# Four PSUM banks for the last block's column and chunk units, and an earlier start for the layer 2 activation, in the DLRM tower's phase C

A Trainium2 kernel in raw Bass, reviewed for correctness before it was run.

## The reference

~~~python
import numpy as np
import jax
import jax.numpy as jnp
def _softmax(x, axis=-1):
    return jax.nn.softmax(x, axis=axis)
def _gelu(x):
    return jax.nn.gelu(x, approximate=True)
def _silu(x):
    return jax.nn.silu(x)
def _sigmoid(x):
    return jax.nn.sigmoid(x)
def _layernorm(x, axis=-1, eps=1e-05):
    m = jnp.mean(x, axis=axis, keepdims=True)
    v = jnp.var(x, axis=axis, keepdims=True)
    return (x - m) / jnp.sqrt(v + eps)
def _scatter_add(tgt, idx, src, axis=0):
    return tgt.at[idx].add(src)
def _segment_sum(src, seg, n):
    return jax.ops.segment_sum(src, seg, n)
kernel_name = 'mk_dlrm_tower_d1_rec_r8_5d1e10'
def setup_inputs(seed: int=0):
    np.random.seed(seed)
    _w = jnp.asarray
    def _rec_inputs():
        import jax
        import jax.numpy as jnp
        _tk = jax.random.key(seed)
        ids = jnp.stack([jax.random.randint(jax.random.fold_in(_tk, 200 + f), (2048,), 0, v, jnp.int32) for f, v in enumerate([12500, 1250, 12500, 1250, 125000, 12500, 1000, 1000, 1000, 1000, 1000, 12500, 1000, 12500, 12500, 12500, 1000, 1250, 1250, 1250, 12500, 1000, 1000, 1250, 1250, 1000])], axis=1)
        tbl_0 = 0.05 * jax.random.normal(jax.random.fold_in(_tk, 500 + 0), (12500, 128), jnp.float32)
        tbl_1 = 0.05 * jax.random.normal(jax.random.fold_in(_tk, 500 + 1), (1250, 128), jnp.float32)
        tbl_2 = 0.05 * jax.random.normal(jax.random.fold_in(_tk, 500 + 2), (12500, 128), jnp.float32)
        tbl_3 = 0.05 * jax.random.normal(jax.random.fold_in(_tk, 500 + 3), (1250, 128), jnp.float32)
        tbl_4 = 0.05 * jax.random.normal(jax.random.fold_in(_tk, 500 + 4), (125000, 128), jnp.float32)
        tbl_5 = 0.05 * jax.random.normal(jax.random.fold_in(_tk, 500 + 5), (12500, 128), jnp.float32)
        tbl_6 = 0.05 * jax.random.normal(jax.random.fold_in(_tk, 500 + 6), (1000, 128), jnp.float32)
        tbl_7 = 0.05 * jax.random.normal(jax.random.fold_in(_tk, 500 + 7), (1000, 128), jnp.float32)
        tbl_8 = 0.05 * jax.random.normal(jax.random.fold_in(_tk, 500 + 8), (1000, 128), jnp.float32)
        tbl_9 = 0.05 * jax.random.normal(jax.random.fold_in(_tk, 500 + 9), (1000, 128), jnp.float32)
        tbl_10 = 0.05 * jax.random.normal(jax.random.fold_in(_tk, 500 + 10), (1000, 128), jnp.float32)
        tbl_11 = 0.05 * jax.random.normal(jax.random.fold_in(_tk, 500 + 11), (12500, 128), jnp.float32)
        tbl_12 = 0.05 * jax.random.normal(jax.random.fold_in(_tk, 500 + 12), (1000, 128), jnp.float32)
        tbl_13 = 0.05 * jax.random.normal(jax.random.fold_in(_tk, 500 + 13), (12500, 128), jnp.float32)
        tbl_14 = 0.05 * jax.random.normal(jax.random.fold_in(_tk, 500 + 14), (12500, 128), jnp.float32)
        tbl_15 = 0.05 * jax.random.normal(jax.random.fold_in(_tk, 500 + 15), (12500, 128), jnp.float32)
        tbl_16 = 0.05 * jax.random.normal(jax.random.fold_in(_tk, 500 + 16), (1000, 128), jnp.float32)
        tbl_17 = 0.05 * jax.random.normal(jax.random.fold_in(_tk, 500 + 17), (1250, 128), jnp.float32)
        tbl_18 = 0.05 * jax.random.normal(jax.random.fold_in(_tk, 500 + 18), (1250, 128), jnp.float32)
        tbl_19 = 0.05 * jax.random.normal(jax.random.fold_in(_tk, 500 + 19), (1250, 128), jnp.float32)
        tbl_20 = 0.05 * jax.random.normal(jax.random.fold_in(_tk, 500 + 20), (12500, 128), jnp.float32)
        tbl_21 = 0.05 * jax.random.normal(jax.random.fold_in(_tk, 500 + 21), (1000, 128), jnp.float32)
        tbl_22 = 0.05 * jax.random.normal(jax.random.fold_in(_tk, 500 + 22), (1000, 128), jnp.float32)
        tbl_23 = 0.05 * jax.random.normal(jax.random.fold_in(_tk, 500 + 23), (1250, 128), jnp.float32)
        tbl_24 = 0.05 * jax.random.normal(jax.random.fold_in(_tk, 500 + 24), (1250, 128), jnp.float32)
        tbl_25 = 0.05 * jax.random.normal(jax.random.fold_in(_tk, 500 + 25), (1000, 128), jnp.float32)
        _rk = jax.random.fold_in(_tk, 7)
        r_bottom_output = -0.000520686 + 1.00062 * jax.random.normal(jax.random.fold_in(_rk, 101), (2048, 128), jnp.float32)
        W_top1 = 0.0456912 * jax.random.normal(jax.random.fold_in(_tk, 801), (479, 512), jnp.float32)
        W_top2 = 0.0441942 * jax.random.normal(jax.random.fold_in(_tk, 802), (512, 256), jnp.float32)
        W_top3 = 0.0625 * jax.random.normal(jax.random.fold_in(_tk, 803), (256, 1), jnp.float32)
        b_top1 = jnp.zeros((512,), jnp.float32)
        b_top2 = jnp.zeros((256,), jnp.float32)
        return (r_bottom_output, ids, tbl_0, tbl_1, tbl_2, tbl_3, tbl_4, tbl_5, tbl_6, tbl_7, tbl_8, tbl_9, tbl_10, tbl_11, tbl_12, tbl_13, tbl_14, tbl_15, tbl_16, tbl_17, tbl_18, tbl_19, tbl_20, tbl_21, tbl_22, tbl_23, tbl_24, tbl_25, W_top1, b_top1, W_top2, b_top2, W_top3)
    r_bottom_output, ids, tbl_0, tbl_1, tbl_2, tbl_3, tbl_4, tbl_5, tbl_6, tbl_7, tbl_8, tbl_9, tbl_10, tbl_11, tbl_12, tbl_13, tbl_14, tbl_15, tbl_16, tbl_17, tbl_18, tbl_19, tbl_20, tbl_21, tbl_22, tbl_23, tbl_24, tbl_25, W_top1, b_top1, W_top2, b_top2, W_top3 = _rec_inputs()
    def _L0_rec_setup():
        import jax, jax.numpy as jnp
        import numpy as np
        NUM_FEATURES = 27
        _TRIU_I, _TRIU_J = np.triu_indices(NUM_FEATURES, k=1)
        key = jax.random.key(seed)
        k1, k2 = jax.random.split(key)
        bottom_output = jax.random.normal(k1, (2048, 128), dtype=jnp.float32)
        embeddings = jax.random.normal(k2, (2048, 26, 128), dtype=jnp.float32)
        return {'bottom_output': bottom_output, 'embeddings': embeddings}
    _L0_rec_all = _L0_rec_setup()
    _L0_rec_in = {k: v for k, v in _L0_rec_all.items() if k in ()}
    del _L0_rec_all
    return {'r_bottom_output': r_bottom_output, 'ids': ids, 'tbl_0': tbl_0, 'tbl_1': tbl_1, 'tbl_2': tbl_2, 'tbl_3': tbl_3, 'tbl_4': tbl_4, 'tbl_5': tbl_5, 'tbl_6': tbl_6, 'tbl_7': tbl_7, 'tbl_8': tbl_8, 'tbl_9': tbl_9, 'tbl_10': tbl_10, 'tbl_11': tbl_11, 'tbl_12': tbl_12, 'tbl_13': tbl_13, 'tbl_14': tbl_14, 'tbl_15': tbl_15, 'tbl_16': tbl_16, 'tbl_17': tbl_17, 'tbl_18': tbl_18, 'tbl_19': tbl_19, 'tbl_20': tbl_20, 'tbl_21': tbl_21, 'tbl_22': tbl_22, 'tbl_23': tbl_23, 'tbl_24': tbl_24, 'tbl_25': tbl_25, 'W_top1': W_top1, 'b_top1': b_top1, 'W_top2': W_top2, 'b_top2': b_top2, 'W_top3': W_top3}
def reference(r_bottom_output, ids, tbl_0, tbl_1, tbl_2, tbl_3, tbl_4, tbl_5, tbl_6, tbl_7, tbl_8, tbl_9, tbl_10, tbl_11, tbl_12, tbl_13, tbl_14, tbl_15, tbl_16, tbl_17, tbl_18, tbl_19, tbl_20, tbl_21, tbl_22, tbl_23, tbl_24, tbl_25, W_top1, b_top1, W_top2, b_top2, W_top3):
    import jax
    import jax.numpy as jnp
    def _L0_rec_ref(bottom_output, embeddings):
        import jax, jax.numpy as jnp
        import numpy as np
        NUM_FEATURES = 27
        _TRIU_I, _TRIU_J = np.triu_indices(NUM_FEATURES, k=1)
        all_emb = jnp.concatenate([bottom_output[:, None, :], embeddings], axis=1)
        gram = jnp.einsum('bfd,bgd->bfg', all_emb, all_emb)
        return gram[:, _TRIU_I, _TRIU_J]
    e = jnp.stack([tbl_0[ids[:, 0]], tbl_1[ids[:, 1]], tbl_2[ids[:, 2]], tbl_3[ids[:, 3]], tbl_4[ids[:, 4]], tbl_5[ids[:, 5]], tbl_6[ids[:, 6]], tbl_7[ids[:, 7]], tbl_8[ids[:, 8]], tbl_9[ids[:, 9]], tbl_10[ids[:, 10]], tbl_11[ids[:, 11]], tbl_12[ids[:, 12]], tbl_13[ids[:, 13]], tbl_14[ids[:, 14]], tbl_15[ids[:, 15]], tbl_16[ids[:, 16]], tbl_17[ids[:, 17]], tbl_18[ids[:, 18]], tbl_19[ids[:, 19]], tbl_20[ids[:, 20]], tbl_21[ids[:, 21]], tbl_22[ids[:, 22]], tbl_23[ids[:, 23]], tbl_24[ids[:, 24]], tbl_25[ids[:, 25]]], axis=1)
    z = _L0_rec_ref(r_bottom_output, e)
    z = z.reshape(z.shape[0], -1)
    h = jnp.concatenate([z, r_bottom_output], axis=1)
    h = jnp.maximum(h @ W_top1 + b_top1, 0.0)
    h = jnp.maximum(h @ W_top2 + b_top2, 0.0)
    y = h @ W_top3
    return y
_drawn_inputs = setup_inputs
def setup_inputs(seed=0):
    import zlib
    import numpy as np
    out = dict(_drawn_inputs(seed))
    spreads = {'b_top1': (0.0, 0.1), 'b_top2': (0.0, 0.1)}
    factors = {}
    for name, (base, spread) in spreads.items():
        noise = np.random.default_rng([zlib.crc32(name.encode()), seed]).standard_normal(out[name].shape)
        drawn = base * np.exp(spread * noise) if base else spread * noise
        out[name] = jnp.asarray(drawn.astype(out[name].dtype))
    for name, factor in factors.items():
        out[name] = (out[name] * factor).astype(out[name].dtype)
    return out
~~~

## The kernel before

This version passed the check below.

~~~python
import concourse.bass as bass
from concourse import mybir
from contextlib import ExitStack
TABLES = 26
F = TABLES + 1
D = 128
BATCH = 2048
N1, N2 = 512, 256
S, J = 4, 64
BLOCK = S * J
BLOCKS = BATCH // BLOCK
HALVES = BLOCK // 128
GM = S * F
GW = F - 1
ONEHOT = [6, 7, 8, 9, 10, 12]
RAW = 3
VP, VK = 125, 8
BUFFER = [0, 1, 2, 3, 0, 1, 2, 3, 2]
ROWS = [(0, 1), (2, 3), (4, 5), (11, 13), (14, 15), (17, 18), (16, 21), (19, 20), (22, 23), (24, 25)]
NO, NR = len(ONEHOT), len(ROWS)
EXTRA = 6
SHARED = 8
SHARED_TABLE = NO + 2
BY_ONEHOT = ONEHOT + list(ROWS[EXTRA]) + [ROWS[SHARED][0]]
GROUPS = [(g, 3) for g in range(1, 25, 3)] + [(25, 2)]
def group_columns():
    at, out = 0, []
    for g, n in GROUPS:
        out.append(at)
        at += n * (g + n - 1)
    return out, at
GROUP_AT, ZUSED = group_columns()
ZC = 3
ZW = ZC * 128
A_UNITS = [[("onehot", n) for n in range(NO // 2)],
           [("rows", p) for p in range(7)] + [("bottom", 0)] + [("rows", p) for p in range(7, NR)]]
NA = [len(units) for units in A_UNITS]
C_UNITS = [("columns", q) for q in range(9)] + [("chunk", c) for c in range(ZC)] + \
          [("layer1", 0), ("layer1", 1), ("layer2", 0), ("layer3", 0)]
NC = len(C_UNITS) // 2
NHI = ZC + 4
GSETS = 8
STEPS = [("rows", 0), ("onehot", 0), ("C", 0), ("C", 1), ("rows", 1), ("C", 2), ("C", 3), ("onehot", (1, 0, 4)),
         ("C", 4), ("C", 5), ("onehot", (1, 4, 8)), ("C", 6), ("C", 7), ("rows", 2), ("onehot", (2, 0, 4)), ("C", 8),
         ("rows", 3), ("onehot", (2, 4, 8)), ("C", 9), ("rows", 4), ("C", 10), ("onehot", 3), ("C", 11), ("rows", 5),
         ("C", 12), ("rows", 6), ("C", 13), ("bottom", 0), ("onehot", 4), ("C", 14), ("rows", 7), ("onehot", (5, 0, 4)),
         ("rows", 8), ("onehot", (5, 4, 8)), ("rows", 9), ("C", 15)] + [("B", k) for k in range(GSETS)]
FIRST_STEPS = [("onehot", 0), ("rows", 0), ("onehot", 1), ("rows", 1), ("onehot", 2), ("rows", 2), ("onehot", 3),
               ("rows", 3), ("onehot", 4), ("rows", 4), ("onehot", 5), ("rows", 5), ("rows", EXTRA), ("bottom", 0)] + \
              [("rows", p) for p in range(EXTRA + 1, NR)] + [("B", k) for k in range(GSETS)]
LAST_OF_UNIT = [(1, 4, 8), 3, (5, 4, 8)]
ALL = range(VK)
MAKE = {("C", 0): [(2, 0, range(0, 4))], ("C", 1): [(2, 0, [4, 5])], ("C", 3): [(2, 0, [6, 7])], ("C", 12): [(4, 0, ALL)], ("C", 13): [(5, 0, ALL)],
        ("bottom", 0): [(SHARED_TABLE, 0, ALL)], ("rows", 7): [(3, 1, ALL)], ("C", 15): [(0, 1, ALL)],
        **{("B", k): [(1, 1, [k])] for k in range(GSETS)}}
MADE_AHEAD = (3, 0, 1)
def dlrm_tower(nc, bottom, ids, ids_by_table, tables, w1, b1, w2, b2, w3, identity, vocab, out):
    fp32, fp32r, i32 = mybir.dt.float32, mybir.dt.float32r, mybir.dt.int32
    ALU = mybir.AluOpType
    ACT = mybir.ActivationFunctionType
    ctx = ExitStack()
    with ctx:
        def sb(name, shape, dt=fp32):
            return ctx.enter_context(nc.sbuf_tensor(name, shape, dt))
        def pb(name, shape):
            return ctx.enter_context(nc.psum_tensor(name, shape, fp32))
        def sem(name):
            return ctx.enter_context(nc.semaphore(name))
        idx = [sb(f"idx{i}", [128, HALVES, TABLES], i32) for i in range(2)]
        rows = sb("rows", [128, NR, 2, HALVES, D])
        bottom_rows = sb("bottom_rows", [128, HALVES, D])
        ids_bc = sb("ids_bc", [128, len(BY_ONEHOT), BLOCK], i32)
        onehot = sb("onehot", [128, max(BUFFER) + 1, VK, BLOCK], fp32r)
        table_hi = sb("table_hi", [128, NO, VK * D], fp32r)
        table_lo = sb("table_lo", [128, NO, VK * D], fp32r)
        vocab_sb = sb("vocab_sb", [128, VK])
        ident = sb("ident", [128, 128])
        XT = sb("XT", [128, J, S, F])
        bottom_hi = sb("bottom_hi", [128, BLOCK], fp32r)
        bottom_lo = sb("bottom_lo", [128, BLOCK], fp32r)
        gram = sb("gram", [GM, J, GW])
        pairs = sb("pairs", [J, S, ZW])
        pairs_hi = sb("pairs_hi", [128, ZC, BLOCK], fp32r)
        pairs_lo = sb("pairs_lo", [128, ZC, BLOCK], fp32r)
        h1_hi = sb("h1_hi", [128, N1 // 128, BLOCK], fp32r)
        h1_lo = sb("h1_lo", [128, N1 // 128, BLOCK], fp32r)
        h2 = sb("h2", [128, N2 // 128, BLOCK])
        h1 = h2
        y = sb("y", [1, 2, BLOCK])
        w1_hi = sb("w1_hi", [128, N1 // 128, N1], fp32r)
        w1_lo = sb("w1_lo", [128, N1 // 128, N1], fp32r)
        w2_hi = sb("w2_hi", [128, N1 // 128, N2], fp32r)
        w2_lo = sb("w2_lo", [128, N1 // 128, N2], fp32r)
        w3_sb = sb("w3_sb", [128, N2 // 128])
        b1_sb = sb("b1_sb", [128, N1 // 128])
        b2_sb = sb("b2_sb", [128, N2 // 128])
        with nc.sbuf_tensor("raw", [128, RAW, VK * D], fp32) as raw:
            pass
        shared = sb("shared", [128, 2, VK * D], fp32r)
        psA = [pb(f"psA{i}", [128, 512]) for i in range(2)]
        psG = [pb(f"psG{i}", [128, 2, 512]) for i in range(2)]
        psC = [pb(f"psC{i}", [128, 512]) for i in range(2)]
        idx_ready = [sem(f"idx_ready{i}") for i in range(2)]
        rows_ready = [sem(f"rows_ready{p}") for p in range(NR)]
        bottom_ready = sem("bottom_ready")
        bottom_split = sem("bottom_split")
        ids_ready = [sem(f"ids_ready{i}") for i in range(len(BY_ONEHOT))]
        onehot_made = [sem(f"onehot_made{t}") for t in range(len(BY_ONEHOT))]
        onehot_used = [sem(f"onehot_used{t}") for t in range(NO)]
        raw_ready = [sem(f"raw_ready{i}") for i in range(RAW)]
        hi_made = sem("hi_made")
        raw_split = sem("raw_split")
        consts_ready = sem("consts_ready")
        vocab_ready = sem("vocab_ready")
        weights_ready = sem("weights_ready")
        pads_set = sem("pads_set")
        a_full = [sem(f"a_full{i}") for i in range(2)]
        a_done = [sem(f"a_done{i}") for i in range(2)]
        g_full = sem("g_full")
        g_part = [sem(f"g_part_{e}") for e in ("vector", "scalar")]
        g_done = [sem(f"g_done{e}") for e in ("vector", "scalar")]
        c_full = [sem(f"c_full{i}") for i in range(2)]
        c_hi_made = sem("c_hi_made")
        h1_split = sem("h1_split")
        c_done = [sem(f"c_done{i}") for i in range(2)]
        out_done = [sem(f"out_done{i}") for i in range(2)]
        XT_by_feature = XT[:, :, :, :].rearrange("p j s f -> p f s j")
        def xt_views(kind, n):
            if kind == "bottom":
                return XT_by_feature[:, 0:1, :, :], psA[1][:, 0:BLOCK].rearrange("p (f s j) -> p f s j", s=S, j=J)
            a, b = ROWS[n] if kind == "rows" else ONEHOT[2 * n:2 * n + 2]
            src = psA[kind == "rows"][:, 0:2 * BLOCK].rearrange("p (f s j) -> p f s j", s=S, j=J)
            return XT_by_feature[:, a + 1:b + 2:b - a, :, :], src
        def a_count(bank, unit, m):
            return m * NA[bank] + (A_UNITS[bank].index(unit) + 1)
        def as_register(engine, count):
            return count if isinstance(count, int) else engine.to_reg(count)
        def table_parts(t):
            if t < NO:
                return table_hi[0:VP, t, :], table_lo[0:VP, t, :]
            if t == SHARED_TABLE:
                return [shared[0:VP, i, :] for i in (0, 1)]
            at = 2 * (t - NO)
            return [w[0:VP, at:at + 2, :].rearrange("p t n -> p (t n)") for w in (w1_hi, w1_lo)]
        def two_d(w):
            return w.rearrange("p t n -> p (t n)")
        w1_pieces = w1.rearrange("(i t p) n -> i p t n", i=2, p=128)
        PIECES = [(*table_parts(t), VP) for t in range(NO + 2)] + [(two_d(w2_hi[:, :, :]), two_d(w2_lo[:, :, :]), 128)] + \
                 [(two_d(w1_hi[:, i:i + 2, :]), two_d(w1_lo[:, i:i + 2, :]), 128) for i in (0, 2)] + \
                 [(*table_parts(SHARED_TABLE), VP)]
        assert (len(PIECES) - 1) % RAW == RAW - 1
        block = ctx.enter_context(nc.Block())
        @block.sync
        def _(sp):
            def load_idx(m, at, parity):
                sp.dma_start(idx[parity][:, :, :], ids[bass.ds(at, BLOCK), :].rearrange(
                    "(h p) f -> p h f", p=128)).then_inc(idx_ready[parity], 16)
            def load_bottom(at):
                sp.dma_start(bottom_rows[:, :, :], bottom[bass.ds(at, BLOCK), :].rearrange(
                    "(h p) d -> p h d", p=128)).then_inc(bottom_ready, 16)
            def load_ids(i, at):
                sp.dma_start(ids_bc[:, i, :], ids_by_table[BY_ONEHOT[i]:BY_ONEHOT[i] + 1, bass.ds(at, BLOCK)]
                             .partition_broadcast(128)).then_inc(ids_ready[i], 16)
            def load_piece(n):
                if n >= RAW:
                    sp.wait_ge(raw_split, n - RAW + 1)
                if n < NO + 2 or n == len(PIECES) - 1:
                    src = tables[BY_ONEHOT[min(n, SHARED_TABLE)]].rearrange("(p k) d -> p (k d)", k=VK)
                    sp.dma_start(raw[0:112, n % RAW, :], src[0:112, :]).then_inc(raw_ready[n % RAW], 16)
                    sp.dma_start(raw[112:VP, n % RAW, :], src[112:VP, :]).then_inc(raw_ready[n % RAW], 16)
                else:
                    src = w1_pieces[n - NO - 3] if n > NO + 2 else w2.rearrange("(t p) n -> p t n", p=128)
                    sp.dma_start(raw[:, n % RAW, :].rearrange("p (t n) -> p t n", t=src.shape[1]),
                                 src).then_inc(raw_ready[n % RAW], 32)
            load_idx(0, 0, 0)
            load_piece(0)
            sp.dma_start(vocab_sb[0:VP, :], vocab).then_inc(vocab_ready, 16)
            load_ids(0, 0)
            load_ids(1, 0)
            load_piece(1)
            sp.dma_start(ident[:, :], identity).then_inc(consts_ready, 16)
            load_piece(2)
            for i in range(2, NO + 2):
                load_ids(i, 0)
            load_idx(1, BLOCK, 1)
            load_bottom(0)
            for n in range(RAW, NO + 2):
                load_piece(n)
            for i in (2,) + MADE_AHEAD:
                sp.wait_ge(onehot_made[i], 1)
                load_ids(i, BLOCK)
            load_ids(SHARED_TABLE, BLOCK)
            for n in range(NO + 2, len(PIECES)):
                load_piece(n)
            sp.dma_start(w3_sb[:, :], w3).then_inc(weights_ready, 16)
            sp.dma_start(b1_sb[:, :], b1).then_inc(weights_ready, 16)
            sp.dma_start(b2_sb[:, :], b2).then_inc(weights_ready, 16)
            def store_y(m, parity):
                sp.wait_ge(c_done[1], (m + 1) * NC)
                sp.dma_start(out[bass.ds(m * BLOCK, BLOCK), :].rearrange("b o -> o b"),
                             y[:, parity, :]).then_inc(out_done[parity], 16)
            def refill(m, i, odd, running=True, more=2):
                for t in (2, 4, 5)[not running:]:
                    sp.wait_ge(onehot_made[t], m + 1)
                    load_ids(t, (m + 1) * BLOCK)
                sp.wait_ge(a_full[1], a_count(1, ("bottom", 0), m))
                load_bottom((m + 1) * BLOCK)
                if odd:
                    sp.wait_ge(onehot_made[SHARED_TABLE], i + 1)
                    load_ids(SHARED_TABLE, (m + 2) * BLOCK)
                if more >= 2:
                    for t in MADE_AHEAD:
                        sp.wait_ge(onehot_made[t], m + 2)
                        load_ids(t, (m + 2) * BLOCK)
                    sp.wait_ge(rows_ready[NR - 1], (m + 1) * 64)
                    load_idx(m + 2, (m + 2) * BLOCK, odd)
                if running:
                    store_y(m - 1, 1 - odd)
            refill(0, 0, 0, running=False)
            refill(1, 0, 1)
            with sp.Fori(1, BLOCKS // 2 - 1) as i:
                refill(i * 2, i, 0)
                refill(i * 2 + 1, i, 1)
            refill(BLOCKS - 2, BLOCKS // 2 - 1, 0, more=1)
            store_y(BLOCKS - 2, 0)
            store_y(BLOCKS - 1, 1)
            for parity in range(2):
                sp.wait_ge(out_done[parity], BLOCKS // 2 * 16)
        @block.gpsimd
        def _(pool):
            def gather_block(m, parity, visit, reuse=True):
                pool.wait_ge(idx_ready[parity], (visit + 1) * 16)
                for p, pair in enumerate(ROWS):
                    if p == EXTRA and not reuse:
                        continue
                    if reuse:
                        count = as_register(pool, a_count(1, ("rows", p), m - 1))
                        pool.wait_ge(idx_ready[parity], 16)
                        pool.wait_ge(a_full[1], count)
                    for n, t in enumerate(pair):
                        if (p, n) == (SHARED, 0) and parity == 1:
                            continue
                        for h in range(HALVES):
                            nc.gpsimd.indirect_dma_start(
                                rows[:, p, n, h, :], None, tables[t],
                                bass.IndirectOffsetOnAxis(ap=idx[parity][:, h, t:t + 1], axis=0),
                            ).then_inc(rows_ready[p], 16)
            gather_block(0, 0, 0, reuse=False)
            gather_block(1, 1, 0)
            with pool.Fori(1, BLOCKS // 2) as i:
                gather_block(i * 2, 0, i)
                gather_block(i * 2 + 1, 1, i)
        @block.tensor
        def _(pe):
            def onehot_products(features, t, slices):
                for k in slices:
                    for q, part in enumerate(table_parts(t)):
                        last = nc.tensor.matmul(features, part[:, k * D:(k + 1) * D], onehot[0:VP, BUFFER[t], k, :],
                                                start=(k == 0 and q == 0), stop=(k == VK - 1 and q == 1))
                return last
            def onehot_table(t, m, first, slices=ALL):
                if 0 in slices:
                    if t % 2 == 0 and not (first and t == 0):
                        pe.wait_ge(a_done[0], a_count(0, ("onehot", t // 2), m) - 1)
                    if first:
                        pe.wait_ge(raw_split, t + 1)
                    pe.wait_ge(onehot_made[t], m + 1)
                last = onehot_products(psA[0][:, t % 2 * BLOCK:(t % 2 + 1) * BLOCK], t, slices)
                if VK - 1 in slices:
                    last.then_inc(a_full[0] if t % 2 == 1 else onehot_used[t], 1)
            def bottom_output(m, first):
                pe.wait_ge(a_done[1], a_count(1, ("bottom", 0), m) - 1)
                if first:
                    pe.wait_ge(consts_ready, 16)
                pe.wait_ge(bottom_ready, (m + 1) * 16)
                for h in range(HALVES):
                    last = nc.tensor.transpose(psA[1][:, h * 128:(h + 1) * 128], bottom_rows[:, h, :], ident[:, :])
                last.then_inc(a_full[1], 1)
            def extra_tables(m):
                pe.wait_ge(a_done[1], a_count(1, ("rows", EXTRA), m) - 1)
                for i, t in enumerate((NO, NO + 1)):
                    pe.wait_ge(raw_split, t + 1)
                    pe.wait_ge(onehot_made[t], 1)
                    last = onehot_products(psA[1][:, i * BLOCK:(i + 1) * BLOCK], t, ALL)
                last.then_inc(a_full[1], 1)
            def gathered_rows(p, m, i, odd, first):
                if not (first and p == 0):
                    pe.wait_ge(a_done[1], a_count(1, ("rows", p), m) - 1)
                if first:
                    pe.wait_ge(consts_ready, 16)
                if p == SHARED and odd:
                    pe.wait_ge(raw_split, len(PIECES))
                    pe.wait_ge(onehot_made[SHARED_TABLE], i + 1)
                    onehot_products(psA[1][:, 0:BLOCK], SHARED_TABLE, ALL)
                if p == EXTRA:
                    pe.wait_ge(rows_ready[p], m * 64)
                elif p == SHARED:
                    pe.wait_ge(rows_ready[p], i * 96 + (96 if odd else 64))
                else:
                    pe.wait_ge(rows_ready[p], (m + 1) * 64)
                for n in range(1 if p == SHARED and odd else 0, 2):
                    for h in range(HALVES):
                        last = nc.tensor.transpose(psA[1][:, (n * HALVES + h) * 128:(n * HALVES + h + 1) * 128],
                                                   rows[:, p, n, h, :], ident[:, :])
                last.then_inc(a_full[1], 1)
            def phase_b(k, m, first):
                if k == 0:
                    for i in range(2):
                        pe.wait_ge(a_done[i], (m + 1) * NA[i])
                if not first or k >= 2:
                    for e in range(2):
                        pe.wait_ge(g_done[e], m * GSETS + k - 1)
                for i in range(8):
                    last = nc.tensor.matmul(psG[k % 2][0:GM, i // 4, (i % 4) * S * GW:(i % 4 + 1) * S * GW],
                                            XT[:, 8 * k + i, :, :].rearrange("p s f -> p (s f)"), XT[:, 8 * k + i, :, 1:F],
                                            start=True, stop=True)
                last.then_inc(g_full, 1)
            def layer(out_rows, w_hi, w_lo, n, features, chunks, ends):
                columns = slice(n * 128, (n + 1) * 128)
                products = [p for t in chunks for hi, lo in [features[t]]
                            for p in ((w_hi[:, t, columns], hi), (w_hi[:, t, columns], lo), (w_lo[:, t, columns], hi))]
                for q, (w, x) in enumerate(products):
                    last = nc.tensor.matmul(out_rows, w, x, start=(ends[0] and q == 0),
                                            stop=(ends[1] and q == len(products) - 1))
                return last
            def phase_c(u, m, first):
                kind, n = C_UNITS[u]
                bank = psC[u % 2]
                bank_free = as_register(pe, m * NC + u // 2)
                if kind == "columns":
                    grams_there = as_register(pe, (m + 1) * GSETS)
                    pe.wait_ge(consts_ready, 16)
                    if n == 0:
                        for i in range(2):
                            pe.wait_ge(g_done[i], grams_there)
                elif kind == "chunk":
                    columns_there = [as_register(pe, m * NC + 5 - i) for i in range(2)]
                    pe.wait_ge(pads_set, 1)
                    if n == 0:
                        for i in range(2):
                            pe.wait_ge(c_done[i], columns_there[i])
                if not first or u >= 2:
                    pe.wait_ge(c_done[u % 2], bank_free)
                if kind == "columns":
                    g0, count = GROUPS[n]
                    for i in range(count):
                        last = nc.tensor.transpose(bank[0:J, i * GM:(i + 1) * GM], gram[:, :, g0 - 1 + i],
                                                   ident[0:GM, 0:GM])
                elif kind == "chunk":
                    for s in range(S):
                        last = nc.tensor.transpose(bank[:, s * J:(s + 1) * J], pairs[:, s, n * 128:(n + 1) * 128],
                                                   ident[0:J, 0:J])
                elif kind == "layer1":
                    if n == 0:
                        pe.wait_ge(bottom_split, m + 1)
                        if first:
                            pe.wait_ge(raw_split, len(PIECES) - 1)
                            pe.wait_ge(weights_ready, 3 * 16)
                    features = [(pairs_hi[:, t, :], pairs_lo[:, t, :]) for t in range(ZC)] + \
                               [(bottom_hi[:, :], bottom_lo[:, :])]
                    chunk_order = (ZC, 0, 1, 2)
                    for i in range(2):
                        for t in chunk_order:
                            if n == 0 and i == 0 and t < ZC:
                                unit = C_UNITS.index(("chunk", t))
                                pe.wait_ge(c_done[unit % 2], m * NC + (unit // 2 + 1))
                            last = layer(bank[:, i * BLOCK:(i + 1) * BLOCK], w1_hi, w1_lo, 2 * n + i, features,
                                         [t], (t == chunk_order[0], t == chunk_order[-1]))
                elif kind == "layer2":
                    features = [(h1_hi[:, t, :], h1_lo[:, t, :]) for t in range(N1 // 128)]
                    for i in range(2):
                        for t in range(N1 // 128):
                            if i == 0 and t % 2 == 0:
                                pe.wait_ge(h1_split, m * 2 + (t // 2 + 1))
                            elif i == 0:
                                pe.wait_ge(c_done[t // 2], m * NC + 7)
                            last = layer(bank[:, i * BLOCK:(i + 1) * BLOCK], w2_hi, w2_lo, i, features,
                                         [t], (t == 0, t == N1 // 128 - 1))
                else:
                    pe.wait_ge(c_done[0], m * NC + 8)
                    for t in range(N2 // 128):
                        last = nc.tensor.matmul(bank[0:1, 0:BLOCK], w3_sb[:, t:t + 1], h2[:, t, :],
                                                start=(t == 0), stop=(t == N2 // 128 - 1))
                last.then_inc(c_full[u % 2], 1)
            def block_steps(m, i, odd, first=False, second=False):
                for step, n in FIRST_STEPS if first else STEPS:
                    if first and (step, n) == ("rows", EXTRA):
                        extra_tables(m)
                    elif step == "onehot":
                        if isinstance(n, tuple):
                            onehot_table(n[0], m, first, range(n[1], n[2]))
                        else:
                            onehot_table(n, m, first)
                    elif step == "rows":
                        gathered_rows(n, m, i, odd, first)
                    elif step == "bottom":
                        bottom_output(m, first)
                    elif step == "B":
                        phase_b(n, m, first)
                    elif not first:
                        phase_c(n, m - 1, second)
            block_steps(0, 0, 0, first=True)
            block_steps(1, 0, 1, second=True)
            with pe.Fori(1, BLOCKS // 2) as i:
                block_steps(i * 2, i, 0)
                block_steps(i * 2 + 1, i, 1)
            for u in range(len(C_UNITS)):
                phase_c(u, BLOCKS - 1, False)
        def gram_views(k, b, s):
            rows_to = F * (s + 1)
            src = psG[k % 2][0:rows_to, b, 0:4 * S * GW].rearrange("p (j s g) -> p j s g", s=S, g=GW)[:, :, s, :]
            return gram[0:rows_to, 8 * k + 4 * b:8 * k + 4 * b + 4, :], src
        def parts(k, s, m):
            return (m * GSETS + k) * (S - 1) + (S - s)
        def pair_views(n):
            g0, count = GROUPS[n]
            width = g0 + count - 1
            src = psC[n % 2][0:J, 0:count * GM].rearrange("p (g s f) -> p g s f", s=S, f=F)[:, :, :, 0:width]
            dst = pairs[:, :, GROUP_AT[n]:GROUP_AT[n] + count * width].rearrange("p s (g f) -> p g s f", g=count)
            return dst, src
        @block.vector
        def _(dve):
            nc.vector.memset(pairs[:, :, ZUSED:], 0.0).then_inc(pads_set, 1)
            def make_onehot(t, m, slices=ALL, first=False, visit=None):
                if 0 in slices:
                    dve.wait_ge(ids_ready[t], (m + 1 if visit is None else visit + 1) * 16)
                if 0 in slices and not (first and t < 4):
                    if t == SHARED_TABLE:
                        dve.wait_ge(onehot_used[2], m + 1)
                    elif t == 2 and not first:
                        dve.wait_ge(a_full[1], a_count(1, ("rows", SHARED), m - 1))
                    elif t == 3 and not first:
                        dve.wait_ge(a_full[0], a_count(0, ("onehot", 1), m - 1))
                    elif t >= 4:
                        if t % 2 == 1:
                            dve.wait_ge(a_full[0], a_count(0, ("onehot", (t - 4) // 2), m))
                        else:
                            dve.wait_ge(onehot_used[t - 4], m + 1)
                    elif t == 0:
                        dve.wait_ge(onehot_used[4], m)
                    else:
                        dve.wait_ge(a_full[0], a_count(0, ("onehot", 2), m - 1))
                for k in slices:
                    last = nc.vector.tensor_scalar(onehot[0:VP, BUFFER[t], k, :], ids_bc[0:VP, t, :],
                                                   vocab_sb[0:VP, k:k + 1], None, ALU.is_equal)
                if VK - 1 in slices:
                    last.then_inc(onehot_made[t], 1)
            def split_piece(n):
                hi, lo, lanes = PIECES[n]
                dve.wait_ge(hi_made, n + 1)
                nc.vector.tensor_tensor(lo, raw[0:lanes, n % RAW, :], hi.bitcast(fp32),
                                        ALU.subtract).then_inc(raw_split, 1)
            def phase_a(n, m):
                dve.wait_ge(a_full[0], a_count(0, ("onehot", n), m))
                dst, src = xt_views("onehot", n)
                nc.vector.tensor_copy(dst, src).then_inc(a_done[0], 1)
            def bottom_output(m):
                dve.wait_ge(a_done[1], a_count(1, ("bottom", 0), m))
                nc.vector.tensor_tensor(bottom_lo[:, :].rearrange("p (s j) -> p s j", s=S),
                                        XT[:, :, :, 0].rearrange("p j s -> p s j"),
                                        bottom_hi[:, :].bitcast(fp32).rearrange("p (s j) -> p s j", s=S),
                                        ALU.subtract).then_inc(bottom_split, 1)
            def phase_b(k, m):
                dve.wait_ge(g_full, m * GSETS + k + 1)
                for s in reversed(range(S)):
                    dst, src = gram_views(k, 0, s)
                    if s < S - 1:
                        dve.wait_ge(g_part[0], parts(k, s + 1, m))
                    nc.vector.tensor_copy(dst, src).then_inc(g_part[0] if s else g_done[0], 1)
            def phase_c(u, m):
                kind, n = C_UNITS[u]
                if kind == "chunk":
                    dve.wait_ge(c_hi_made, m * NHI + n + 1)
                    nc.vector.tensor_tensor(pairs_lo[:, n, :], psC[u % 2][:, 0:BLOCK],
                                            pairs_hi[:, n, :].bitcast(fp32), ALU.subtract).then_inc(c_done[u % 2], 1)
                elif kind == "layer1":
                    for i in range(2):
                        dve.wait_ge(c_hi_made, m * NHI + (ZC + 2 * n + i + 1))
                        nc.vector.tensor_tensor(h1_lo[:, 2 * n + i, :], h1[:, i, :], h1_hi[:, 2 * n + i, :].bitcast(fp32),
                                                ALU.subtract).then_inc(c_done[u % 2] if i else h1_split, 1)
                elif u % 2 == 0:
                    dve.wait_ge(c_full[0], m * NC + u // 2 + 1)
                    if kind == "columns":
                        dst, src = pair_views(n)
                        last = nc.vector.tensor_copy(dst, src)
                    else:
                        for i in range(2):
                            last = nc.vector.tensor_scalar(h2[:, i, :], psC[0][:, i * BLOCK:(i + 1) * BLOCK],
                                                           b2_sb[:, i:i + 1], 0.0, ALU.add, ALU.max)
                    last.then_inc(c_done[0], 1)
            def first_block():
                dve.wait_ge(vocab_ready, 16)
                for t in range(NO + 2):
                    split_piece(t)
                    make_onehot(t, 0, first=True)
                    if t in (2, 4):
                        phase_a((t - 2) // 2, 0)
                phase_a(2, 0)
                split_piece(NO + 2)
                dve.wait_ge(a_full[1], a_count(1, ("rows", EXTRA), 0))
                bottom_output(0)
                make_onehot(3, 1)
                split_piece(NO + 3)
                make_onehot(0, 1)
                split_piece(NO + 4)
                dve.wait_ge(raw_split, len(PIECES) - 1)
                split_piece(NO + 5)
                for k in range(GSETS):
                    make_onehot(1, 1, [k])
                    phase_b(k, 0)
            def block_steps(m, i, odd, second=False, final=False):
                if second:
                    dve.wait_ge(weights_ready, 3 * 16)
                for step, n in STEPS:
                    for t, ahead, slices in MAKE.get((step, n), []):
                        if t == SHARED_TABLE:
                            if odd:
                                make_onehot(t, m, visit=i)
                        elif not (final and ahead):
                            make_onehot(t, m + ahead, slices)
                    if step == "onehot" and n in LAST_OF_UNIT:
                        phase_a(LAST_OF_UNIT.index(n), m)
                    elif step == "bottom":
                        bottom_output(m)
                    elif step == "B":
                        phase_b(n, m)
                    elif step == "C":
                        phase_c(n, m - 1)
            first_block()
            block_steps(1, 0, 1, second=True)
            with dve.Fori(1, BLOCKS // 2 - 1) as i:
                block_steps(i * 2, i, 0)
                block_steps(i * 2 + 1, i, 1)
            block_steps(BLOCKS - 2, BLOCKS // 2 - 1, 0)
            block_steps(BLOCKS - 1, BLOCKS // 2 - 1, 1, final=True)
            for u in range(len(C_UNITS)):
                phase_c(u, BLOCKS - 1)
        @block.scalar
        def _(act):
            def split_piece(n):
                hi, lo, lanes = PIECES[n]
                act.wait_ge(raw_ready[n % RAW], (n // RAW + 1) * 32)
                nc.scalar.copy(hi, raw[0:lanes, n % RAW, :]).then_inc(hi_made, 1)
            def phase_a(kind, n, m):
                act.wait_ge(a_full[1], a_count(1, (kind, n), m))
                if kind == "bottom":
                    nc.scalar.copy(bottom_hi[:, :], psA[1][:, 0:BLOCK])
                dst, src = xt_views(kind, n)
                nc.scalar.copy(dst, src).then_inc(a_done[1], 1)
            def phase_b(k, m):
                act.wait_ge(g_full, m * GSETS + k + 1)
                for s in reversed(range(S)):
                    dst, src = gram_views(k, 1, s)
                    if s < S - 1:
                        act.wait_ge(g_part[1], parts(k, s + 1, m))
                    nc.scalar.copy(dst, src).then_inc(g_part[1] if s else g_done[1], 1)
            def phase_c(u, m, visit, parity):
                kind, n = C_UNITS[u]
                if kind == "chunk":
                    act.wait_ge(c_full[u % 2], m * NC + u // 2 + 1)
                    nc.scalar.copy(pairs_hi[:, n, :], psC[u % 2][:, 0:BLOCK]).then_inc(c_hi_made, 1)
                elif kind == "layer1":
                    act.wait_ge(c_full[u % 2], m * NC + u // 2 + 1)
                    if n == 1:
                        act.wait_ge(c_done[0], m * NC + 7)
                    for i in range(2):
                        for h in (h1[:, i, :], h1_hi[:, 2 * n + i, :]):
                            last = nc.scalar.activation(h, psC[u % 2][:, i * BLOCK:(i + 1) * BLOCK],
                                                        ACT.Relu, bias=b1_sb[:, 2 * n + i:2 * n + i + 1])
                        last.then_inc(c_hi_made, 1)
                elif u % 2 == 1:
                    act.wait_ge(c_full[1], m * NC + u // 2 + 1)
                    if kind == "columns":
                        dst, src = pair_views(n)
                        last = nc.scalar.copy(dst, src)
                    else:
                        if not (isinstance(visit, int) and visit == 0):
                            act.wait_ge(out_done[parity], visit * 16)
                        last = nc.scalar.copy(y[:, parity, :], psC[1][0:1, 0:BLOCK])
                    last.then_inc(c_done[1], 1)
            def block_steps(m, i, odd, first=False, second=False):
                if second:
                    act.wait_ge(weights_ready, 3 * 16)
                if first:
                    for n in range(4):
                        split_piece(n)
                SPLIT_HERE = [("rows", 1), ("rows", 2), ("rows", 3), ("rows", 4), ("rows", EXTRA),
                              ("rows", EXTRA + 2), ("rows", EXTRA + 3), ("B", 0)]
                for step, n in FIRST_STEPS if first else STEPS:
                    if first and (step, n) in SPLIT_HERE:
                        if n == 0:
                            act.wait_ge(raw_split, len(PIECES) - 2)
                        split_piece(4 + SPLIT_HERE.index((step, n)))
                    if step in ("rows", "bottom"):
                        phase_a(step, n, m)
                    elif step == "B":
                        phase_b(n, m)
                    elif step == "C" and not first:
                        phase_c(n, m - 1, i if odd else i - 1, 1 - odd)
            block_steps(0, 0, 0, first=True)
            block_steps(1, 0, 1, second=True)
            block_steps(2, 1, 0)
            block_steps(3, 1, 1)
            with act.Fori(2, BLOCKS // 2) as i:
                block_steps(i * 2, i, 0)
                block_steps(i * 2 + 1, i, 1)
            for u in range(len(C_UNITS)):
                phase_c(u, BLOCKS - 1, BLOCKS // 2 - 1, 1)
def w1_rows():
    rows = [-1] * ZW
    for (g0, count), at in zip(GROUPS, GROUP_AT):
        width = g0 + count - 1
        for i in range(count):
            for f in range(g0 + i):
                rows[at + i * width + f] = f * F - f * (f + 1) // 2 + (g0 + i - f - 1)
    pairs = F * (F - 1) // 2
    return rows + list(range(pairs, pairs + D))
def kernel(**inputs):
    import numpy as np
    import concourse.bacc as bacc
    from concourse.bass_utils import run_bass_kernel_spmd as run
    nc = bacc.Bacc("TRN2", target_bir_lowering=False, num_devices=1)
    src = np.array(w1_rows())
    w1 = np.zeros((ZW + D, N1), inputs["W_top1"].dtype)
    w1[src >= 0] = np.asarray(inputs["W_top1"])[src[src >= 0]]
    arrays = {
        "bottom": inputs["r_bottom_output"],
        "ids": inputs["ids"],
        "ids_by_table": np.asarray(inputs["ids"]).T,
        **{f"tbl_{t}": inputs[f"tbl_{t}"] for t in range(TABLES)},
        "w1": w1,
        "b1": np.asarray(inputs["b_top1"]).reshape(N1 // 128, 128).T,
        "w2": inputs["W_top2"],
        "b2": np.asarray(inputs["b_top2"]).reshape(N2 // 128, 128).T,
        "w3": np.asarray(inputs["W_top3"]).reshape(N2 // 128, 128).T,
        "identity": np.eye(128, dtype=np.float32),
        "vocab": np.arange(VP * VK, dtype=np.float32).reshape(VP, VK),
    }
    arrays = {f"in_{k}": np.ascontiguousarray(a) for k, a in arrays.items()}
    aps = {k[3:]: nc.dram_tensor(k, a.shape, mybir.dt.from_np(a.dtype), kind="ExternalInput").ap()
           for k, a in arrays.items()}
    out = nc.dram_tensor("out_y", (BATCH, 1), mybir.dt.float32, kind="ExternalOutput").ap()
    dlrm_tower(nc, aps["bottom"], aps["ids"], aps["ids_by_table"], [aps[f"tbl_{t}"] for t in range(TABLES)],
               aps["w1"], aps["b1"], aps["w2"], aps["b2"], aps["w3"], aps["identity"], aps["vocab"], out)
    return run(nc, [arrays], core_ids=[0]).results[0]["out_y"]
~~~

## The change

The tail of the kernel runs phase C of the last block alone, with nothing left for the PE to interleave. In that block the column and chunk units rotate over `psC + psA` instead of `psC` only, so the PE can run four units ahead of the evacuations. In every block, layer 2 now posts `h2_half_full` after its first 128 output features. The vector engine can then apply bias and ReLU to that half while the PE computes the second.

~~~diff
--- before.py
+++ after.py
@@ -121,8 +121,9 @@
         g_done = [sem(f"g_done{e}") for e in ("vector", "scalar")]
         c_full = [sem(f"c_full{i}") for i in range(2)]
         c_hi_made = sem("c_hi_made")
         h1_split = sem("h1_split")
+        h2_half_full = sem("h2_half_full")
         c_done = [sem(f"c_done{i}") for i in range(2)]
         out_done = [sem(f"out_done{i}") for i in range(2)]
         XT_by_feature = XT[:, :, :, :].rearrange("p j s f -> p f s j")
         def xt_views(kind, n):
@@ -132,8 +133,12 @@
             src = psA[kind == "rows"][:, 0:2 * BLOCK].rearrange("p (f s j) -> p f s j", s=S, j=J)
             return XT_by_feature[:, a + 1:b + 2:b - a, :, :], src
         def a_count(bank, unit, m):
             return m * NA[bank] + (A_UNITS[bank].index(unit) + 1)
+        def c_bank(u, m):
+            if isinstance(m, int) and m == BLOCKS - 1 and u < C_UNITS.index(("layer1", 0)):
+                return (psC + psA)[u % 4]
+            return psC[u % 2]
         def as_register(engine, count):
             return count if isinstance(count, int) else engine.to_reg(count)
         def table_parts(t):
             if t < NO:
@@ -324,9 +329,10 @@
                                             stop=(ends[1] and q == len(products) - 1))
                 return last
             def phase_c(u, m, first):
                 kind, n = C_UNITS[u]
-                bank = psC[u % 2]
+                bank = c_bank(u, m)
+                four_banks = c_bank(2, m) is not psC[0] and 2 <= u < C_UNITS.index(("layer1", 0))
                 bank_free = as_register(pe, m * NC + u // 2)
                 if kind == "columns":
                     grams_there = as_register(pe, (m + 1) * GSETS)
                     pe.wait_ge(consts_ready, 16)
@@ -338,9 +344,12 @@
                     pe.wait_ge(pads_set, 1)
                     if n == 0:
                         for i in range(2):
                             pe.wait_ge(c_done[i], columns_there[i])
-                if not first or u >= 2:
+                if four_banks:
+                    if u >= 4:
+                        pe.wait_ge(c_done[u % 2], m * NC + (u - 4) // 2 + 1)
+                elif not first or u >= 2:
                     pe.wait_ge(c_done[u % 2], bank_free)
                 if kind == "columns":
                     g0, count = GROUPS[n]
                     for i in range(count):
@@ -375,8 +384,10 @@
                             elif i == 0:
                                 pe.wait_ge(c_done[t // 2], m * NC + 7)
                             last = layer(bank[:, i * BLOCK:(i + 1) * BLOCK], w2_hi, w2_lo, i, features,
                                          [t], (t == 0, t == N1 // 128 - 1))
+                        if i == 0:
+                            last.then_inc(h2_half_full, 1)
                 else:
                     pe.wait_ge(c_done[0], m * NC + 8)
                     for t in range(N2 // 128):
                         last = nc.tensor.matmul(bank[0:1, 0:BLOCK], w3_sb[:, t:t + 1], h2[:, t, :],
@@ -411,12 +422,12 @@
             src = psG[k % 2][0:rows_to, b, 0:4 * S * GW].rearrange("p (j s g) -> p j s g", s=S, g=GW)[:, :, s, :]
             return gram[0:rows_to, 8 * k + 4 * b:8 * k + 4 * b + 4, :], src
         def parts(k, s, m):
             return (m * GSETS + k) * (S - 1) + (S - s)
-        def pair_views(n):
+        def pair_views(n, m):
             g0, count = GROUPS[n]
             width = g0 + count - 1
-            src = psC[n % 2][0:J, 0:count * GM].rearrange("p (g s f) -> p g s f", s=S, f=F)[:, :, :, 0:width]
+            src = c_bank(n, m)[0:J, 0:count * GM].rearrange("p (g s f) -> p g s f", s=S, f=F)[:, :, :, 0:width]
             dst = pairs[:, :, GROUP_AT[n]:GROUP_AT[n] + count * width].rearrange("p s (g f) -> p g s f", g=count)
             return dst, src
         @block.vector
         def _(dve):
@@ -470,22 +481,26 @@
             def phase_c(u, m):
                 kind, n = C_UNITS[u]
                 if kind == "chunk":
                     dve.wait_ge(c_hi_made, m * NHI + n + 1)
-                    nc.vector.tensor_tensor(pairs_lo[:, n, :], psC[u % 2][:, 0:BLOCK],
+                    nc.vector.tensor_tensor(pairs_lo[:, n, :], c_bank(u, m)[:, 0:BLOCK],
                                             pairs_hi[:, n, :].bitcast(fp32), ALU.subtract).then_inc(c_done[u % 2], 1)
                 elif kind == "layer1":
                     for i in range(2):
                         dve.wait_ge(c_hi_made, m * NHI + (ZC + 2 * n + i + 1))
                         nc.vector.tensor_tensor(h1_lo[:, 2 * n + i, :], h1[:, i, :], h1_hi[:, 2 * n + i, :].bitcast(fp32),
                                                 ALU.subtract).then_inc(c_done[u % 2] if i else h1_split, 1)
                 elif u % 2 == 0:
-                    dve.wait_ge(c_full[0], m * NC + u // 2 + 1)
                     if kind == "columns":
-                        dst, src = pair_views(n)
+                        dve.wait_ge(c_full[0], m * NC + u // 2 + 1)
+                        dst, src = pair_views(n, m)
                         last = nc.vector.tensor_copy(dst, src)
                     else:
                         for i in range(2):
+                            if i == 0:
+                                dve.wait_ge(h2_half_full, m + 1)
+                            else:
+                                dve.wait_ge(c_full[0], m * NC + u // 2 + 1)
                             last = nc.vector.tensor_scalar(h2[:, i, :], psC[0][:, i * BLOCK:(i + 1) * BLOCK],
                                                            b2_sb[:, i:i + 1], 0.0, ALU.add, ALU.max)
                     last.then_inc(c_done[0], 1)
             def first_block():
@@ -557,9 +572,9 @@
             def phase_c(u, m, visit, parity):
                 kind, n = C_UNITS[u]
                 if kind == "chunk":
                     act.wait_ge(c_full[u % 2], m * NC + u // 2 + 1)
-                    nc.scalar.copy(pairs_hi[:, n, :], psC[u % 2][:, 0:BLOCK]).then_inc(c_hi_made, 1)
+                    nc.scalar.copy(pairs_hi[:, n, :], c_bank(u, m)[:, 0:BLOCK]).then_inc(c_hi_made, 1)
                 elif kind == "layer1":
                     act.wait_ge(c_full[u % 2], m * NC + u // 2 + 1)
                     if n == 1:
                         act.wait_ge(c_done[0], m * NC + 7)
@@ -570,9 +585,9 @@
                         last.then_inc(c_hi_made, 1)
                 elif u % 2 == 1:
                     act.wait_ge(c_full[1], m * NC + u // 2 + 1)
                     if kind == "columns":
-                        dst, src = pair_views(n)
+                        dst, src = pair_views(n, m)
                         last = nc.scalar.copy(dst, src)
                     else:
                         if not (isinstance(visit, int) and visit == 0):
                             act.wait_ge(out_done[parity], visit * 16)
~~~

## The check

The check is the build for the chip, then a run in the instruction-level simulator with its race detector on. The run must end, and the outputs must be finite and agree with the reference within bounds. The ways it can end:

A. it passes
B. a data race: two accesses to the same memory (SBUF, PSUM or DRAM) that nothing orders, a PSUM bank conflict among them
C. a semaphore race: a wait that different increments can meet, or an increment or clear that is not ordered with a wait and can change what the wait sees
D. deadlock or hang: instructions wait on each other for ever, whether the build finds the cycle, the simulator stops, or the run times out
E. NaN or inf turns up in an output or on the way
F. wrong values: finite, but they differ from the reference by more than the check allows
G. a read of memory that was never written or still holds another tile's data, or an access out of bounds
H. the build refuses the kernel: no space, an operand or instruction that the hardware rules do not allow, or a check of the builder such as low-precision accumulation
I. the chip stops the program with an error

## The review, before the run

**Layer 2 half release (least trusted).** Layer 2 is unit 14, so its bank is `psC[0]`, declared `[128, 512]` fp32. That is 2 KiB per partition, exactly one PSUM bank. Half `i=0` goes to columns 0:256 and half `i=1` to columns 256:512, on all 128 partitions.

Before the change, the vector engine waited for `c_full[0]`, posted by the last matmul of `i=1`, so the PE had left the bank. Now `dve.wait_ge(h2_half_full, m + 1)` releases `tensor_scalar(h2[:, 0, :], psC[0][:, 0:BLOCK], ...)` after the last `i=0` matmul.

The PE does not wait there. It goes straight on to 12 matmuls (4 chunks × 3 products) of 256 columns into `psC[0][:, 256:512]`. No semaphore orders those writes with the vector read. The bytes are disjoint, but bank and quadrants are the same.

The Trainium skill's page "PSUM — Partial Sum Buffer" says a TensorE write and a VectorE read in one bank and quadrant collide even at disjoint columns, and that guarding must be by bank. The read covers 256 fp32 elements, a few hundred nanoseconds from PSUM, while the 12 matmuls run for longer, so they overlap. This happens in all eight blocks.

The rest of the kernel never does this. `psG` gives bank 0 to the vector engine and bank 1 to the scalar engine. `psA[0]` is drained only after both tables are in. Layer 1 waits for the whole bank. The earlier pass is therefore no evidence that sharing a bank is tolerated.

**Values in that half.** The `start=True` of `i=1` clears written-bits, not data, and half 0 is already complete. The numbers themselves should be right.

**`h1 = h2` alias.** An early write of `h2[:, 0, :]` must follow the vector engine's read of `h1[:, 0, :]` in layer 1. The `i == 0` pass contains every wait (`h1_split` to m·2+2, both `c_done` to m·8+7), so `h2_half_full` implies that read is done. Safe.

**`h2_half_full` counts.** There is one PE increment per block, and the wait is m+1. No cycle forms. Layer 3 still waits for `c_done[0]` at m·8+8.

**Four banks, selection.** `c_bank` switches only for a Python int m equal to 7 and u < 12. Loop trips carry symbolic m and reach at most block 6 in phase C. PE, vector and scalar all call the final units with `BLOCKS - 1`, so they agree. Columns and chunks use `c_bank` on every side.

**Four banks, reuse.**
- Units 2 and 3 take `psA[0]` and `psA[1]` without a `c_done` wait. Phase B of block 7 already waited for `a_done[i]` at 8·NA[i], so both banks are drained.
- For u ≥ 4 the wait is 56 + (u−4)//2 + 1. Units 4 and 5 need 57, units 6 and 7 need 58, units 8 and 9 need 59, units 10 and 11 need 60. Each equals completion of unit u−4.
- Unit 9 also waits for 61 and 60, so all nine columns are in `pairs` before any chunk transpose.
- Units 12 and 13 return to `psC` with 62 on each semaphore, covering units 8 and 9, the last users of those banks.

**Semaphore order.** `c_done[1]` is raised by the scalar engine for odd columns, then by the vector engine for chunks. The column wait at unit 9 separates them. Layer 1 still waits per chunk for 61, 62 and 62.

**Shapes and space.** Columns use at most 3·108 = 324 of 512 elements in `psA`. All eight banks were already allocated, and one extra semaphore fits. No unwritten PSUM is read.

A: 15%, B: 78%, C: 2%, D: 1%, E: 0.5%, F: 1%, G: 0.5%, H: 1%, I: 1%

Forecast: B

## The result

The version failed with a data race.

~~~text
PsumBankConflict: PSUM bank conflict (core 0): DVE READ(psC0) and the earlier PE WRITE(psC0) both use PSUM bank 6, partitions 0-31, and nothing orders them: the earlier instruction is PE instruction #450 and engine DVE is only synchronized with PE instructions through #438. Two engines may not access one 2048-byte PSUM bank within the same 32-partition quadrant at the same time, reads included and whether or not their bytes overlap (here partitions 0-127 on PE and 0-127 on DVE): the bank is one single-ported RAM per partition and the hardware does not arbitrate. On trn2 the NEFF runs to completion and NRT reports TRAINIUM_NC_ERROR_TYPE_PSUM_COLLISION (NRT_EXEC_COMPLETED_WITH_ERR, code 1004), a colliding read can return corrupted data and a colliding Activation or DVE write is mostly dropped; measured for every pairing of a PE write, an Activation read or write and a DVE read or write in one block, clean across quadrants and across banks. Order the two with a semaphore wait, or put them on different banks. (neuron-cc's scheduler fences such pairs, in a pass concourse does not run; Tile serializes the accesses to each PSUM bank.)
Prior Instruction I-1469 :  PE Matmult out=[dt.float32@psC0_set+256:[[512, 128], [1, 256]]] in=[dt.float32r@h1_hi_set+768:[[1024, 128], [1, 256]], dt.float32r@w2_lo_set+896:[[1024, 128], [1, 128]]] start_tensor_calc=False stop_tensor_calc=True tile_size=(128, 128) tile_position=(0, 0)  update:S[c_full0]++1
Current Instruction I-3021 : DVE TensorScalarPtr wait:S[h2_half_full]>=1 out=[dt.float32@h2_set:[[512, 128], [1, 256]]] in=[dt.float32@psC0_set:[[512, 128], [1, 256]], dt.float32@b2_sb_set:[[2, 128], [1, 1]], 0] op0=AluOpType.add reverse0=False op1=AluOpType.max reverse1=False apply_transpose=False is_tensor_scalar_addr=False is_scalar_tensor_tensor=False is_tensor_tensor_scan=False negate_second_output=False 
~~~

## The repair

A later version passed the same check. Against the failing version:

~~~diff
--- before.py
+++ after.py
@@ -122,7 +122,6 @@
         c_full = [sem(f"c_full{i}") for i in range(2)]
         c_hi_made = sem("c_hi_made")
         h1_split = sem("h1_split")
-        h2_half_full = sem("h2_half_full")
         c_done = [sem(f"c_done{i}") for i in range(2)]
         out_done = [sem(f"out_done{i}") for i in range(2)]
         XT_by_feature = XT[:, :, :, :].rearrange("p j s f -> p f s j")
@@ -385,8 +384,6 @@
                                 pe.wait_ge(c_done[t // 2], m * NC + 7)
                             last = layer(bank[:, i * BLOCK:(i + 1) * BLOCK], w2_hi, w2_lo, i, features,
                                          [t], (t == 0, t == N1 // 128 - 1))
-                        if i == 0:
-                            last.then_inc(h2_half_full, 1)
                 else:
                     pe.wait_ge(c_done[0], m * NC + 8)
                     for t in range(N2 // 128):
@@ -490,16 +487,12 @@
                         nc.vector.tensor_tensor(h1_lo[:, 2 * n + i, :], h1[:, i, :], h1_hi[:, 2 * n + i, :].bitcast(fp32),
                                                 ALU.subtract).then_inc(c_done[u % 2] if i else h1_split, 1)
                 elif u % 2 == 0:
+                    dve.wait_ge(c_full[0], m * NC + u // 2 + 1)
                     if kind == "columns":
-                        dve.wait_ge(c_full[0], m * NC + u // 2 + 1)
                         dst, src = pair_views(n, m)
                         last = nc.vector.tensor_copy(dst, src)
                     else:
                         for i in range(2):
-                            if i == 0:
-                                dve.wait_ge(h2_half_full, m + 1)
-                            else:
-                                dve.wait_ge(c_full[0], m * NC + u // 2 + 1)
                             last = nc.vector.tensor_scalar(h2[:, i, :], psC[0][:, i * BLOCK:(i + 1) * BLOCK],
                                                            b2_sb[:, i:i + 1], 0.0, ALU.add, ALU.max)
                     last.then_inc(c_done[0], 1)
~~~

## Which parts matter

Each of these was run through the same check:

- only the part of the repair at lines 388 to 389 (from `if i == 0:`) of the failing version: deadlocked ("DeadlockException: Deadlock detected! / simulate(): machine quiescent with 27 timeline(s) still parked — deadlock: /   core 0 I-132: parked on SemWait { wait: SyncWait { sync_type: semaphore, id: 126, ant_name: Some("onehot_made3"), wait_mode: sem_ge_imm, wait_value: Some(3), wait_reg: None }, receive_overhead_ns: 0 }")
- only the part of the repair at lines 493 to 494 (from `if kind == "columns":`) of the failing version: passed the check
- only the part of the repair at lines 499 to 502 (from `if i == 0:`) of the failing version: failed with a data race, as before

## Why

**The fault.** Layer 2 is unit 14, so both of its halves go to `psC[0]`. That tensor is `[128, 512]` fp32, which is 2048 bytes per partition, one whole PSUM bank. Half `i=0` fills columns 0:256 and half `i=1` fills columns 256:512, each on all 128 partitions.

The change adds `last.then_inc(h2_half_full, 1)` after the last matmul of `i=0`. It also lets the vector engine start its first `tensor_scalar` on `dve.wait_ge(h2_half_full, m + 1)`. The PE does not stop at that increment. It issues the second half at once: 4 chunks × 3 products = 12 matmuls into the same bank. The PE posts `c_full[0]` only after the last of them, and the vector engine now waits for that only before its second `tensor_scalar`.

**The message by the numbers.** The vector instruction carries `wait:S[h2_half_full]>=1`, so m is 0, and it reads `psC0_set` with no offset, which is half 0. The prior instruction writes `psC0_set+256`. Its weights start at `w2_lo_set+896`, which is 3·256 + 128: chunk 3, second half. It is marked `stop_tensor_calc=True` and updates `c_full0`, so it is the last matmul of layer 2.

It is PE instruction #450, and the vector engine is synchronized only through #438. The difference is 12, exactly the second half. The bytes are disjoint, but the bank and the quadrants are the same, and the checker counts that as a conflict.

**What removes it.** The part at lines 493 to 494 passed the check alone. It moves `dve.wait_ge(c_full[0], m * NC + u // 2 + 1)` ahead of `if kind == "columns":`, so layer 2 passes it too. For unit 14 the value is m·8 + 8, which the PE posts with its last layer 2 matmul. Every PE write of the unit then precedes both vector reads. That is a real ordering, so it cures the race. The price is the early start that the half release was meant to give.

**The other lines.**
- Taking out the two waits in the loop (lines 499 to 502) still raced. The layer 2 branch then had no wait on `c_full[0]` or `h2_half_full` at all.
- Taking out only the increment (lines 388 to 389) deadlocked. The vector engine reaches ("C", 14) in block 1's steps and waits for `h2_half_full` ≥ 1, which nothing raises any more. The third `make_onehot` for table 3 sits later in the same steps, at ("rows", 7). The printed line shows a wait for `onehot_made3` ≥ 3. That value matches the sync engine's `sp.wait_ge(onehot_made[t], m + 2)` in `refill(1, 0, 1)`, although the line names no engine. So the sync engine waits for the vector engine, which waits for an increment that has been removed.
- Once the hoisted wait is in, the semaphore, its increment and its wait order nothing further. Removing them is tidying.
- The four-bank rotation for the last block stays in the repaired version, which passes. It had no part in the failure.

**Not settled.** The run stopped at the first report, so it shows block 0 only. The same lines serve every block, but no message shows another one. The message proves missing order. It does not show that the two instructions overlapped in time, and no output values were seen. Sending the second half to a different bank would keep the early start, but it was not run.

## On a chip

Yes, whenever the vector read really coincides with the second-half matmuls. The Trainium skill's PSUM page reports, as measured on trn2, that a TensorE write and a VectorE read on one bank and quadrant raise a collision even at disjoint columns: the run ends with status 1004 and the reader mostly gets wrong data. How often this kernel would hit that overlap was not measured.

## The review in hindsight

The forecast was right, and so was the place. The deciding step was to go past the byte ranges: "No semaphore orders those writes with the vector read. The bytes are disjoint, but bank and quadrants are the same." The review also counted the 12 matmuls left after the early release, which is the gap between #438 and #450 in the message.

One inference went too far: "so they overlap. This happens in all eight blocks." It compared two durations and took for granted that the vector engine stands at the wait when `h2_half_full` is posted. For the first seven blocks' phase C that engine works through `STEPS` in order, with other work between ("C", 13) and ("C", 14), and may arrive later. For the last block it goes from unit 13 straight to that wait, so there the overlap is likely, though it was not measured. The conflict rests on the missing order, which the code shows without any timing, and the message shows it for one block.

The checks on the four-bank rotation hold: those lines stay in the version that passed.

## What to carry to other kernels

When a change releases part of a PSUM tensor early, compare banks and quadrants, not byte ranges: if the producer goes on writing the same 2 KiB bank, disjoint columns do not make the read safe. Look at what the producer issues after the new increment, and order the read and those writes to the same bank and quadrants with a semaphore wait (here the reader waits for the last of them), or put them on different banks. If an early release is withdrawn, put back the full wait first: taking out only the increment left its waiter stuck, and taking out only the new waits left the read unordered.
